# A change to a kernel

A Trainium2 kernel in raw Bass. Each change is traced through the code before it is run; then its result is given, and at the end why.

## The inputs

The reference program's inputs, by name, type and shape:

~~~text
x: float32 [32, 128, 128]
ctx_512: float32 [32, 128, 64]
g_xattn: float32 [1]
g_ffn: float32 [1]
L0_xattn_Wq: float32 [128, 1024]
L0_xattn_Wk: float32 [64, 1024]
L0_xattn_Wv: float32 [64, 1024]
L0_xattn_Wo: float32 [1024, 128]
L0_xattn_bo: float32 [128]
L0_ffn_gate_w: float32 [32, 128]
L0_ffn_gate_bias: float32 [32]
L0_ffn_expert_gate: float32 [32, 64, 128]
L0_ffn_expert_up: float32 [32, 64, 128]
L0_ffn_expert_down: float32 [32, 128, 64]
L0_ffn_shared_gate: float32 [128, 128]
L0_ffn_shared_up: float32 [128, 128]
L0_ffn_shared_down: float32 [128, 128]
~~~

## The kernel

This version passes the check below. Parts that the changes do not touch are left out, as marked.

~~~python
from contextlib import ExitStack
import concourse.bass as bass
from concourse import mybir
F32 = mybir.dt.float32
F32R = mybir.dt.float32r
BF16 = mybir.dt.bfloat16
I32 = mybir.dt.int32
ACT = mybir.ActivationFunctionType
ALU = mybir.AluOpType
AX_X = mybir.AxisListType.X
P = 128
NB = 32
D = 128
HEADS, HD, CD = 16, 64, 64
PAIRS = HEADS // 2
CB = 4
NCH = NB // CB
CT = CB * P
NE, EI = 32, 64
# ... lines 20 to 24 left out
WSTEP = WCOLS // NB
SCALE = float(HD) ** -0.5
# ... lines 27 to 38 left out
SLOTS = 6
# ... lines 40 to 51 left out
LATE = {NB - 2: 3, NB - 1: 12}
NORM_AT = {(8, 1): ((NB - 1, 0),), (9, 1): ((NB - 1, 1),)}
def build(nc, x, ctx_nat, ctx_t, g_xattn, g_ffn, wq_t, wk_t, wv_t, wo, bo, router_t, router_bias, experts, out):
    with ExitStack() as stack:
        def sb(name, shape, dt=F32):
            return stack.enter_context(nc.sbuf_tensor(name, shape, dt))
        def sem(name):
            return stack.enter_context(nc.semaphore(name))
        def raw(ap):
            return ap.bitcast(F32)
        def flat(ap, n):
            return ap.rearrange({3: "p a b -> p (a b)", 4: "p a b c -> p (a b c)"}[n])
        x_sb = sb("x_sb", [P, NB, D])
# ... lines 65 to 72 left out
        wq_pair, wk_diag, wv_diag, wo_pair = (
# ... lines 74 to 80 left out
        a_hi = sb("a_hi", [P, PAIRS, P], F32R)
        a_lo = sb("a_lo", [P, PAIRS, P], F32R)
# ... lines 83 to 92 left out
        mean_var = sb("mean_var", [P, 2, NB, 2])
        mean_var_now = sb("mean_var_now", [P, CB, 2])
        ln_small = sb("ln_small", [P, 8, 2 * CB])
        rstd = sb("rstd", [P, 2, NB])
# ... lines 97 to 115 left out
        tail = slice(WCOLS - 2 * 3 * CD, WCOLS)
        keys_hi, keys_lo = (w[:, tail].rearrange("p (s n) -> p s n", s=2) for w in (w_hi, w_lo))
        spare = sb("spare", [P, 2 * CB * NE])
        silu_low, risen = spare[:, 0:CB * NE], spare[:, CB * NE:2 * CB * NE]
        ln_large = spare[:, 0:8 * NB_SEAM].rearrange("p (k n) -> p k n", k=8)
        top_in_group = silu_low.rearrange("p (b g k) -> p b g k", b=CB, g=GROUPS)
        group_score = sb("group_score", [P, CB, GROUPS + 6])
        group_pick = sb("group_pick", [P, CB, 8])
        group_mask = sb("group_mask", [P, CB, GROUPS])
        masked = sb("masked", [P, CB, NE])
        expert_top = sb("expert_top", [P, CB, 8])
        expert_left = sb("expert_left", [P, CB, NE])
        weight = sb("weight", [P, CB, NE])
        weight_inv = sb("weight_inv", [P, CB])
        weight_rows = sb("weight_rows", [NE, CT])
        wbc = sb("wbc", [P, WBC_SLOTS, 2, CT])
        u_raw = (wbc[:, 0:2, :, :], wbc[:, 2:4, :, :], u_even, u_odd)
        rows_dram = nc.dram_tensor("rows_dram", (NCH, NE, CT), F32, kind="Internal").ap()
        inverse_dram = nc.dram_tensor("inverse_dram", (2, 2, 2 * CT), F32, kind="Internal").ap()
        bank = [stack.enter_context(nc.psum_tensor(f"bank{i}", [P, 512], F32)) for i in range(8)]
        scores_ps, ut_ps, small_ps = bank[0:2], bank[6], bank[7]
# ... lines 137 to 143 stand in the diff
        last_y_ps, last_out_ps = (y_ps[:, 0:CT // 2], route_ps[:, 0:CT // 2]), (misc_ps, gate_ps[1])
        x_in = [sem(f"x_in{n}") for n in range(NCH)]
        wqk_in = [sem("wqk_in0"), sem("wqk_in1")]
        wvo_in, small_in, router_in = sem("wvo_in"), sem("small_in"), sem("router_in")
        keys_in = [sem(f"keys_in{b}") for b in range(CB)]
        raw_in = [sem(f"raw_in{b}") for b in range(CB)]
        wraw_in = [sem("wraw_in0"), sem("wraw_in1")]
        maxrow_in = [sem("maxrow_in0"), sem("maxrow_in1")]
        result_free = sem("result_free")
        zeroed, const_step, const_ready = sem("zeroed"), sem("const_step"), sem("const_ready")
        neg_zeroed, neg_ready = sem("neg_zeroed"), sem("neg_ready")
        tanh_ready, bo_ready = sem("tanh_ready"), sem("bo_ready")
        fold_done, ahi_ready, alo_ready, c_ready = (
            sem("fold_done"), sem("ahi_ready"), sem("alo_ready"), sem("c_ready"))
        ln_step, xn_ready = [sem("ln_step"), sem("ln2_step")], sem("xn_ready")
        rstd_step, means_kept = [sem("rstd_step"), sem("rstd2_step")], sem("means_kept")
        newton_step = sem("newton_step")
        early_step, root_ready = sem("early_step"), sem("root_ready")
        xt_done, xhi_ready, xlo_ready = sem("xt_done"), sem("xhi_ready"), sem("xlo_ready")
        xt_begun, xhi_begun, xlo_begun = sem("xt_begun"), sem("xhi_begun"), sem("xlo_begun")
        g_done, ghi_ready, glo_ready = sem("g_done"), sem("ghi_ready"), sem("glo_ready")
# ... lines 165 to 195 left out
        def pairs_of(h):
            return slice(4 * h, 4 * h + 4)
        def rows(q):
            return slice(q * HD, q * HD + HD)
# ... lines 200 to 207 left out
        def halved(half):
            return slice(half * CT // 2, (half + 1) * CT // 2)
# ... lines 210 to 218 left out
        def rstd_level(seq, eng, which, n, batches, level):
# ... lines 220 to 225 left out
            if level == 0:
# ... lines 227 to 231 left out
                eng.tensor_scalar(w, variance, EPS, -0.5, ALU.add, ALU.mult).then_inc(stepped, 1)
# ... lines 233 to 236 left out
            elif level == 2:
                seq.wait_ge(stepped, base + 3)
                eng.tensor_scalar(first_guess, bits, GUESS_SCALE, None, ALU.mult).then_inc(stepped, 1)
            else:
                guesses = (first_guess, odd_guess, even_guess, rstd[:, which, batches])
                seq.wait_ge(stepped, base + level + 1)
                if newton_op == 0:
                    ins = eng.tensor_tensor(square, guesses[i], guesses[i], ALU.mult)
                elif newton_op == 1:
                    ins = eng.tensor_tensor(product, square, w, ALU.mult)
                elif eng is nc.vector:
                    ins = eng.scalar_tensor_tensor(guesses[i + 1], product, 1.5, guesses[i], ALU.add, ALU.mult)
                else:
                    eng.tensor_scalar(product, product, 1.5, None, ALU.add).then_inc(newton_step, 1)
                    seq.wait_ge(newton_step, i + 1)
                    ins = eng.tensor_tensor(guesses[i + 1], product, guesses[i], ALU.mult)
                ins.then_inc(stepped, 1)
# ... lines 254 to 257 left out
        def _(sp):
# ... lines 259 to 268 left out
            def load_max_row(t, parity, before):
                wait_first(maxt_ready, t + 1)
                wait_first(st_done, 4 * before + 4)
                for q in range(2):
                    sp.dma_start(raw(max_rows[q * HD:q * HD + 1, parity, :, :]),
                                 raw(max_t[q * PAIRS:(q + 1) * PAIRS, parity, :])).then_inc(maxrow_in[parity], 16)
# ... lines 275 to 292 left out
            def load_x(n):
                tiles = slice(CB * n, CB * n + CB)
                sp.dma_start(x_sb[:, tiles, :], x[:, tiles, :]).then_inc(x_in[n], 16)
            load_x(0)
            for h in range(2):
                sp.dma_start(wq_pair[:, pairs_of(h), :], wq_t[:, pairs_of(h), :]).then_inc(wqk_in[h], 16)
                if h == 0:
                    sp.wait_ge(zeroed, 1)
                for q in range(2):
                    load_diag(wk_diag, wk_t, q, pairs_of(h), wqk_in[h])
            load_raw(0, 0)
            sp.wait_ge(zeroed, 2)
            for q in range(2):
                load_diag(wv_diag, wv_t, q, slice(0, PAIRS), wvo_in)
            sp.dma_start(wo_pair, wo).then_inc(wvo_in, 16)
# ... lines 308 to 370 left out
            def load_unit_1():
                for q in range(2):
                    wait_first(norm_ready[q], NB - 2)
# ... lines 374 to 395 left out
            spread_sums(NB - 1, CB - 1)
# ... lines 397 to 400 left out
            store_inverse(NB - 1, (NB - 1) % 2)
            load_group(0, 2)
            for q in range(2):
                spread_inverse(NB - 1, (NB - 1) % 2, q)
# ... lines 405 to 407 left out
            for i in range(2):
                wait_first(result_ready, NCH + i)
                b = CB * (NCH - 1) + i * CB // 2
                sp.dma_start(out[:, b:b + CB // 2, :],
                             result[:, halved(i)].rearrange("p (b d) -> p b d", b=CB // 2)).then_inc(halves_out[i], 16)
# ... lines 413 to 416 left out
        def _(pool):
            nc.gpsimd.memset(wk_diag, 0.0).then_inc(zeroed, 1)
            nc.gpsimd.memset(wv_diag, 0.0).then_inc(zeroed, 1)
            nc.gpsimd.memset(ones_col[:], 1.0).then_inc(const_step, 1)
            nc.gpsimd.memset(ident[:], 0.0).then_inc(const_step, 1)
            nc.gpsimd.memset(raw(max_rows[:]), 0.0).then_inc(const_ready, 1)
# ... lines 423 to 429 left out
            def split_context(b, t, c):
# ... lines 431 to 433 left out
                nc.gpsimd.tensor_tensor(ctx_hi[:, b, :], ctx_raw[:, b, :], ones_col[:].broadcast_to([P, P]), ALU.mult)\
                    .then_inc(ctxhi_ready, 1)
                pool.wait_ge(ctxhi_ready, t + 1)
                nc.gpsimd.tensor_tensor(ctx_lo[:, b, :], ctx_raw[:, b, :], raw(ctx_hi[:, b, :]), ALU.subtract)\
                    .then_inc(ctx_ready, 1)
            def split_keys(b, t, c):
                pool.wait_ge(keys_in[b], 16 * c + 16)
                wait(pool, u_done, 4 * (t - 2) + 4)
                nc.gpsimd.tensor_tensor(keys_hi[:, b % 2, :], ctx_keys[:, b, :], ones_col[:].broadcast_to([P, 3 * CD]),
                                        ALU.mult).then_inc(keyshi_ready, 1)
                pool.wait_ge(keyshi_ready, t + 1 - HALVED_FROM)
                nc.gpsimd.tensor_tensor(keys_lo[:, b % 2, :], ctx_keys[:, b, :], raw(keys_hi[:, b % 2, :]), ALU.subtract)\
                    .then_inc(keyslo_ready, 1)
            def split_weights(slot, t, nth, contexts):
# ... lines 448 to 450 left out
                nc.gpsimd.tensor_tensor(w_hi[:, cols], w_raw[:, slot, :], ones_col[:].broadcast_to([P, WSTEP]),
                                        ALU.mult).then_inc(wsplit_hi, 1)
                pool.wait_ge(wsplit_hi, t + 1)
                nc.gpsimd.tensor_tensor(w_lo[:, cols], w_raw[:, slot, :], raw(w_hi[:, cols]), ALU.subtract)\
# ... lines 455 to 458 left out
                nc.gpsimd.tensor_tensor(tile, tile, bo_gated[:], ALU.add).then_inc(bias_added, 1)
            for b in range(CB):
                split_context(b, b, 0)
            pool.wait_ge(ctx_ready, CB)
            pool.wait_ge(const_ready, 6)
            def x2t_low(c, parity):
                pool.wait_ge(x2hi_ready, c + 1)
                nc.gpsimd.tensor_tensor(x2t_lo[:, parity, :], x2t[:], raw(x2t_hi[:, parity, :]), ALU.subtract)\
                    .then_inc(x2lo_ready, 1)
            def inverse_root(which, n, batches):
                for level in range(GUESS_LEVELS, RSTD_LEVELS):
                    rstd_level(pool, nc.gpsimd, which, n, batches, level)
            def attention(c, first, last):
                for b in range(CB):
                    t = CB * c + b
                    if not first and not last:
                        split_keys(b, t, c)
                    split_weights(b % 2, t, 2 * c + b // 2, NB if last else t + CB)
# ... lines 477 to 486 stand in the diff
                for u in range(UNITS - 2 if last else UNITS):
                    n = UNITS * c + u
                    pool.wait_ge(hidhi_ready, n + 1)
                    wait(pool, down_done, free_of(SLOTS, c, u))
                    nc.gpsimd.tensor_tensor(hid_lo[:, u % SLOTS, :], hid[:, u % HIDS, :], raw(hid_hi[:, u % SLOTS, :]),
                                            ALU.subtract).then_inc(hidlo_ready, 1)
                    if u == 4 and not last:
                        x2t_low(c + 1, 1 - parity)
            in_all_chunks(experts_low)
        @block.scalar
        def _(act):
            def xt_high(i):
                act.wait_ge(xt_done, i + 1)
                wait(act, g_done, 8 * i)
                nc.scalar.activation(xnt_hi[:], ut_ps[:], ACT.Copy).then_inc(xhi_ready, 1)
            def xt_high_half(half):
                act.wait_ge((xt_begun, xt_done)[half], 1)
                nc.scalar.activation(xnt_hi[:, halved(half)], xt_ps[half][:, halved(half)], ACT.Copy)\
                    .then_inc((xhi_begun, xhi_ready)[half], 1)
            def g_high(g, ring, banks=range(4), ps=g_ps):
                for j in banks:
                    act.wait_ge(g_done, 4 * g + j + 1)
                    wait(act, st_done, 8 * g - 8)
                    nc.scalar.activation(g_hi[:, ring, 2 * j:2 * j + 2, :],
                                         ps[j][:].rearrange("p (h n) -> p h n", h=2), ACT.Copy)\
                        .then_inc(ghi_ready, 1)
            def max_out(t, parity, loads_before):
                act.wait_ge(maxt_done, t + 1)
                wait(act, maxrow_in[parity], 32 * loads_before)
                nc.scalar.activation(max_t[:, parity, :], small_ps[0:HEADS, 0:P], ACT.Copy).then_inc(maxt_ready, 1)
            def u_out(t, slot, h, q):
                act.wait_ge(u_done, 4 * t + 2 * h + q + 1)
                if h == 0 and (not isinstance(t, int) or t >= CB):
                    act.wait_ge(norm_ready[q], t - CB + 1)
                held = slice(0, CD + 1 if q == 0 else P)
                nc.scalar.activation(u_raw[slot][held, q, h, :], u_ps[h][q][held, :], ACT.Copy).then_inc(u_ready, 1)
            def x2t_out(c, ps=misc_ps):
                act.wait_ge(xt_done, NCH + c + 1)
                wait(act, x2lo_ready, c)
                nc.scalar.activation(x2t[:], ps[:], ACT.Copy).then_inc(x2t_ready, 1)
            def x2t_high(c, parity):
                act.wait_ge(x2t_ready, c + 1)
                wait(act, up_done, UNITS * (c - 1))
                nc.scalar.activation(x2t_hi[:, parity, :], x2t[:], ACT.Copy).then_inc(x2hi_ready, 1)
            def sigmoid_high(c, ps=route_ps):
                act.wait_ge(logits_done, c + 1)
                nc.scalar.activation(ps[:, 3 * CB * NE:4 * CB * NE], ps[:, 0:CB * NE], ACT.Tanh, scale=0.5).then_inc(sig_ready, 1)
            def sigmoid_low(c, ps=route_ps):
# ... lines 535 to 551 stand in the diff
            act.wait_ge(small_in, 16 * 3)
# ... lines 553 to 561 stand in the diff
                                     early_ps[0][0][i][:].rearrange("p (h n) -> p h n", h=4),
                                     ACT.Copy, scale=tanh_g[:, 0:1]).then_inc(c_ready, 1)
            def exp_of(t, h, q):
                k = 2 * h + q
                act.wait_ge(st_done, 4 * t + k + 1)
                wait(act, u_done, 4 * t + k - 3)
                nc.scalar.activation(probs_t[:, k, :, :], st_ps[h][q][:].rearrange("p (h n) -> p h n", h=4), ACT.Exp)\
                    .then_inc(exp_ready, 1)
            def probs_high(t):
                act.wait_ge(exp_ready, 4 * t + 2)
                wait(act, u_done, 4 * t - 2)
                for q in range(2):
                    nc.scalar.activation(p_hi[q], probs_t[:, q, :, :].rearrange("p h n -> p (h n)"), ACT.Copy)\
                        .then_inc(phi_ready, 1)
            def attention(c, first, last):
                for b in range(CB):
                    t = CB * c + b
                    exp_of(t, 0, 0)
                    exp_of(t, 0, 1)
# ... lines 581 to 588 left out
                    if last and b == 1:
                        x2t_out(0, ut_ps)
# ... lines 591 to 597 left out
                    if last and b == 1:
                        sigmoid_high(0, ut_ps)
                    if b % 2 == 1 and not last:
                        g_high(2 * c + 2 + b // 2, b // 2)
# ... lines 602 to 605 left out
                    if last and b == 1:
                        sigmoid_low(0, ut_ps)
            def weights_out(c, ps=misc_ps):
                act.wait_ge(wt_done, c + 1)
                wait(act, rows_out, 16 * c)
                nc.scalar.activation(weight_rows[:], ps[0:NE, :], ACT.Copy).then_inc(wt_ready, 1)
            in_chunks(act, attention)
            weights_out(0, y_ps)
            def hidden_high(c, u):
                act.wait_ge(hid_ready, UNITS * c + u + 1)
                wait(act, down_done, free_of(SLOTS, c, u))
                nc.scalar.activation(hid_hi[:, u % SLOTS, :], hid[:, u % HIDS, :], ACT.Copy).then_inc(hidhi_ready, 1)
            def y_out(c):
                act.wait_ge(down_done, UNITS * (c + 1))
                nc.scalar.activation(y_t, y_ps[:], ACT.Copy).then_inc(yt_ready, 1)
            def last_y_out(half):
                if half == 0:
# ... lines 623 to 625 left out
                nc.scalar.activation(y_t[:, halved(half)], last_y_ps[half], ACT.Copy).then_inc(yt_ready, 1)
# ... lines 627 to 656 left out
        def _(dve):
# ... lines 658 to 683 left out
            def apply(which, t, batches=range(CB)):
                for b in batches:
                    nc.vector.tensor_scalar(xn[:, b, :], tile_of(t + b),
                                            mean_var[:, which, bass.ds(t + b, 1), 0], rstd[:, which, bass.ds(t + b, 1)],
                                            ALU.subtract, ALU.mult).then_inc(xn_ready, 1)
# ... lines 689 to 696 left out
            def xt_low(i):
                dve.wait_ge(xhi_ready, i + 1)
                nc.vector.tensor_tensor(xnt_lo[:], ut_ps[:], raw(xnt_hi[:]), ALU.subtract).then_inc(xlo_ready, 1)
            def xt_low_half(half):
                dve.wait_ge((xhi_begun, xhi_ready)[half], 1)
                nc.vector.tensor_tensor(xnt_lo[:, halved(half)], xt_ps[half][:, halved(half)], raw(xnt_hi[:, halved(half)]),
                                        ALU.subtract).then_inc((xlo_begun, xlo_ready)[half], 1)
            def g_low(g, ring, banks=range(4), ps=g_ps):
                for j in banks:
                    dve.wait_ge(ghi_ready, 4 * g + j + 1)
                    nc.vector.tensor_tensor(g_lo[:, ring, 2 * j:2 * j + 2, :],
                                            ps[j][:].rearrange("p (h n) -> p h n", h=2),
                                            raw(g_hi[:, ring, 2 * j:2 * j + 2, :]), ALU.subtract)\
                        .then_inc(glo_ready, 1)
# ... lines 711 to 717 left out
            def probs_low(t):
                for q in range(2):
                    dve.wait_ge(phi_ready, 2 * (t - HALVED_FROM) + q + 1)
                    wait(dve, u_done, 4 * (t - 1) + q + 1)
                    nc.vector.tensor_tensor(p_lo[q], probs_t[:, q, :, :].rearrange("p h n -> p (h n)"),
                                            raw(p_hi[q]), ALU.subtract).then_inc(plo_ready, 1)
# ... lines 724 to 727 left out
            def normalise(t, slot, q):
                dve.wait_ge(inverse_in[q], 16 * t + 16)
                wait(dve, attn_done, t - 1)
                nc.vector.tensor_tensor(u_t[rows(q), slot % 2, :, :].rearrange("p i n -> p (i n)"),
                                        u_raw[slot][rows(q), q, :, :].rearrange("p h n -> p (h n)"),
                                        inverse_bc[rows(q), :, :].rearrange("p h n -> p (h n)"), ALU.mult)\
                    .then_inc(norm_ready[q], 1)
            def normalise_half(t, slot, q, h):
                dve.wait_ge(inverse_in[q], 16 * t + 16)
                wait(dve, attn_done, t - 1)
                ins = nc.vector.tensor_tensor(u_t[rows(q), slot % 2, pairs_of(h), :].rearrange("p i n -> p (i n)"),
                                              u_raw[slot][rows(q), q, h, :], inverse_bc[rows(q), h, :], ALU.mult)
                if h == 1:
                    ins.then_inc(norm_ready[q], 1)
# ... lines 742 to 746 left out
            def step(ins):
                ins.then_inc(route_step, 1)
# ... lines 749 to 767 left out
            def sigmoid_high(c):
# ... lines 769 to 773 left out
                step(nc.vector.tensor_scalar(risen, quarter(3), 0.5, 0.5, ALU.mult, ALU.add))
            def sigmoid_low(c):
                so_far(c)
                step(nc.vector.tensor_tensor(quarter(1), silu_low, quarter(1), ALU.mult))
            def sigmoid_rise(c):
                so_far(c)
                step(nc.vector.tensor_tensor(risen, risen, quarter(1), ALU.subtract))
            def sigmoid_risen(c):
                so_far(c)
                step(nc.vector.scalar_tensor_tensor(risen, quarter(0), -1.0, risen, ALU.is_gt, ALU.mult))
# ... lines 784 to 813 left out
            def mask_experts(c):
                so_far(c)
                step(nc.vector.tensor_tensor(
                    flat(masked[:], 3).rearrange("p (b e) -> p b e", e=GE),
                    quarter(3).rearrange("p (b e) -> p b e", e=GE),
                    flat(group_mask[:], 3).unsqueeze(2).broadcast_to([P, CB * GROUPS, GE]), ALU.mult))
# ... lines 820 to 827 left out
            def picked_scores(c):
                so_far(c)
                step(nc.vector.scalar_tensor_tensor(quarter(0), flat(expert_left[:], 3), PICKED,
                                                    quarter(2), ALU.is_equal, ALU.mult))
# ... lines 832 to 840 left out
            def weights_of(c):
# ... lines 842 to 844 left out
                nc.vector.scalar_tensor_tensor(weight[:], by_tile(quarter(0)), ROUTED_SCALING,
                                               weight_inv[:].unsqueeze(2).broadcast_to([P, CB, NE]),
                                               ALU.mult, ALU.mult).then_inc(weight_ready, 1)
# ... lines 848 to 853 left out
                    level(0)
            nc.vector.memset(c_pair[:, 0:4, :], 0.0).then_inc(warm_ready, 1)
            nc.vector.memset(raw(neg_ones[:]), 0.0).then_inc(neg_zeroed, 1)
            dve.wait_ge(neg_zeroed, 1)
            for q in range(2):
                nc.vector.memset(raw(neg_ones[q * HD:q * HD + 1, :]), -1.0).then_inc(neg_ready, 1)
            chunk_stats(0)
            variance = mean_var[:, 0, 0:CB, 1]
            nc.vector.tensor_scalar(early_v, variance, EPS, None, ALU.add).then_inc(early_step, 1)
            nc.vector.tensor_scalar(early_w, variance, EPS, -0.5, ALU.add, ALU.mult).then_inc(early_step, 1)
            dve.wait_ge(root_ready, 1)
            nc.vector.reciprocal(early_guess, early_root).then_inc(early_step, 1)
            dve.wait_ge(early_step, 3)
            nc.vector.tensor_tensor(early_square, early_guess, early_guess, ALU.mult).then_inc(early_step, 1)
            dve.wait_ge(early_step, 4)
            nc.vector.tensor_tensor(early_product, early_square, early_w, ALU.mult).then_inc(early_step, 1)
            dve.wait_ge(early_step, 5)
            nc.vector.scalar_tensor_tensor(rstd[:, 0, 0:CB], early_product, 1.5, early_guess, ALU.add, ALU.mult)\
# ... lines 872 to 889 stand in the diff
            g_low(1, 1, range(4), bank)
            chunk_stats_begin(1)
            for h in range(2):
                for q in range(2):
                    take_max(1, 1, h, q, early_ps[1][h])
            dve.wait_ge(router_in, 32)
            dve.wait_ge(const_ready, 6)
            chunk_stats_end(1)
            def take_maxima(t, parity, h):
                for q in range(2):
                    take_max(t, parity, h, q)
            def first_attention():
                for b in range(CB):
                    take_maxima(b + 2, b % 2, 0)
                    if b == 0:
                        for level in range(GUESS_LEVELS):
                            rstd_level(dve, nc.vector, 0, 1, slice(CB, 2 * CB), level)
                    else:
                        chunk_stats(STATS_AT[b][0])
                    take_maxima(b + 2, b % 2, 1)
                    if b == 0:
                        for level in range(GUESS_LEVELS, RSTD_LEVELS):
                            rstd_level(dve, nc.vector, 0, 1, slice(CB, 2 * CB), level)
# ... lines 913 to 916 left out
                    if b == CB - 1:
                        residual(0)
                        chunk_stats(STATS_AT[b][1])
                        for level in range(GUESS_LEVELS):
                            rstd_level(dve, nc.vector, 0, 2, slice(2 * CB, NB), level)
# ... lines 922 to 925 left out
                    if b % 2 == 1:
                        g_low(2 + b // 2, b // 2)
# ... lines 928 to 931 left out
            def last_attention():
                for b in range(CB):
                    t = NB - CB + b
# ... lines 935 to 937 left out
                    if b == 0:
                        for level in range(GUESS_LEVELS):
                            rstd_level(dve, nc.vector, 1, 0, slice(0, NB_SEAM), level)
# ... lines 941 to 944 left out
                    if b == 0:
                        for level in range(GUESS_LEVELS, RSTD_LEVELS):
                            rstd_level(dve, nc.vector, 1, 0, slice(0, NB_SEAM), level)
# ... lines 948 to 970 left out
                    if b == 1:
                        route_levels[0](0, ut_ps)
# ... lines 973 to 979 left out
            def steady_attention(c):
                for b in range(CB):
# ... lines 982 to 996 left out
                    if b % 2 == 1:
                        normalise_half(t - 2, (b - 2) % CB, 1, 0)
                        g_low(2 * c + 2 + b // 2, b // 2)
# ... lines 1000 to 1006 left out
            residual(NB - 3)
            normalise(NB - 2, CB - 2, 0)
            invert(NB - 1, (NB - 1) % 2)
            normalise(NB - 2, CB - 2, 1)
            def levels_at(c, parity, u, place, first, last):
# ... lines 1012 to 1018 left out
                if c == 1 and place == 1:
                    if u == 1:
                        for b in range(CB):
                            batch_stats(NB - CB + b, b)
                    if u == 2:
                        for b in range(CB):
                            batch_mean(NB - CB + b, b)
                        keep_means(NB - CB)
                    if 3 <= u < 3 + RSTD_LEVELS:
                        rstd_level(dve, nc.vector, 1, 1, slice(NB_SEAM, NB), u - 3)
# ... lines 1029 to 1034 left out
            def result_of(c, half=None):
                cols, batches = slice(0, CT), slice(CB * c, CB * c + CB)
                if half is not None:
                    cols, batches = halved(half), slice(CB * c + half * CB // 2, CB * c + (half + 1) * CB // 2)
                dve.wait_ge(y_done, c + 1 + (half or 0))
                dve.wait_ge(result_free, 16 * c + 16)
                nc.vector.scalar_tensor_tensor(
                    result[:, cols], (misc_ps if half is None else last_out_ps[half])[:, cols], tanh_g[:, 1:2],
                    x_sb[:, batches, :].rearrange("p b d -> p (b d)"), ALU.mult, ALU.add)\
                    .then_inc(result_ready, 1)
            def gate_up(c, u):
# ... lines 1046 to 1048 left out
                if u == 0:
                    wait(dve, hidlo_ready, free_of(HIDS, c, u))
                    nc.vector.tensor_tensor(hid[:, u % HIDS, :], silu_g[:, u % 2, :], up_ps[u % UPS][:], ALU.mult)\
                        .then_inc(hid_ready, 1)
                else:
                    nc.vector.tensor_tensor(up_ps[u % UPS][:], silu_g[:, u % 2, :], up_ps[u % UPS][:], ALU.mult)\
                        .then_inc(gated_ready, 1)
            def weigh_hidden(c, u):
# ... lines 1057 to 1063 left out
                nc.vector.tensor_tensor(hid[:, u % HIDS, :], up_ps[u % UPS][:], wbc[:, group % WBC_SLOTS, i, :],
                                        ALU.mult).then_inc(hid_ready, 1)
# ... lines 1066 to 1081 left out
            for u in (UNITS - 2, UNITS - 1):
                dve.wait_ge(hidhi_ready, UNITS * (NCH - 1) + u + 1)
                nc.vector.tensor_tensor(hid_lo[:, u % SLOTS, :], hid[:, u % HIDS, :], raw(hid_hi[:, u % SLOTS, :]),
                                        ALU.subtract).then_inc(last_lo_ready, 1)
# ... lines 1086 to 1088 left out
        def _(pe):
# ... lines 1090 to 1092 left out
                nc.tensor.matmul(ps, wl, xh, start=False, stop=False)
                return nc.tensor.matmul(ps, wh, xl, start=False, stop=stop)
            def transpose_norm(n, ps):
                pe.wait_ge(xn_ready, CB * n + CB)
                for i in range(CB):
                    ins = nc.tensor.transpose(ps[:, i * P:(i + 1) * P], xn[:, i, :], ident[:])
                ins.then_inc(xt_done, 1)
            def transpose_half(half):
                pe.wait_ge(xn_ready, 2 * half + 2)
                for i in range(2 * half, 2 * half + 2):
                    ins = nc.tensor.transpose(xt_ps[half][:, i * P:(i + 1) * P], xn[:, i, :], ident[:])
                ins.then_inc((xt_begun, xt_done)[half], 1)
            def g_project(ring, chunk, bank_free, banks=range(4), ps=bank):
                if bank_free is None:
                    pe.wait_ge(xlo_begun, 1)
                else:
                    pe.wait_ge(xlo_ready, chunk + 1)
                for j in banks:
# ... lines 1111 to 1118 stand in the diff
                        ins = split_product(ps[j][:, i * 2 * P:(i + 1) * 2 * P],
                                            (a_hi[:, p, :], a_lo[:, p, :]), (xnt_hi[:, cols], xnt_lo[:, cols]))
                    ins.then_inc(g_done, 1)
            def max_scores(t, b, nth, h, ps=scores_ps):
                pe.wait_ge(ghi_ready, 4 * nth + 2 * h + 2)
                if ps is scores_ps:
                    if b % 2 == 0 and h == 0:
                        pe.wait_ge(glo_ready, 4 * nth + 2)
                    wait(pe, max_ready, 4 * t - 2 if h == 0 and isinstance(t, int) and t == 2 else 4 * t + 2 * h)
                pe.wait_ge(ctx_ready, t + 1)
                cols = slice((b % 2) * P, (b % 2 + 1) * P)
                for i in range(4):
                    for q in range(2):
                        ins = nc.tensor.matmul(ps[q][:, i * P:(i + 1) * P],
                                               g_hi[rows(q), (b // 2) % 2, 4 * h + i, cols], ctx_hi[rows(q), b % CB, :],
                                               start=True, stop=True)
                        if i == 3:
                            ins.then_inc(smax_done, 1)
# ... lines 1137 to 1141 left out
            def scores(t, b, nth, h, loads, projections):
                if h == 0:
                    pe.wait_ge(maxrow_in[b % 2], 32 * loads)
                    pe.wait_ge(glo_ready, 4 * (nth if projections is None else projections - 1) + 4)
                wait(pe, u_ready, 4 * t + 2 * h - 2)
                cols = slice((b % 2) * P, (b % 2 + 1) * P)
# ... lines 1148 to 1159 left out
            def weigh_halves(t, b, q):
# ... lines 1161 to 1163 left out
                cols = slice(0, CD + 1) if q == 0 else slice(CD, 3 * CD)
# ... lines 1165 to 1174 left out
                keys = ctx_keys[:, b, 0:CD + 1] if q == 0 else ctx_keys[:, b, CD:3 * CD]
                nc.tensor.matmul(u_ps[h][q][0:CD + 1 if q == 0 else P, :], keys,
                                 probs_t[:, k, :, :].rearrange("p i n -> p (i n)"), start=True, stop=True).then_inc(u_done, 1)
            def route(c, ps):
                pe.wait_ge(x2t_ready, c + 1)
                for i in range(CB):
                    ins = nc.tensor.matmul(ps[:, i * NE:(i + 1) * NE], x2t[:, i * P:(i + 1) * P], router_w[:],
                                           start=True, stop=True)
                ins.then_inc(logits_done, 1)
            def transpose_weights(c, ps):
                pe.wait_ge(weight_ready, c + 1)
                for i in range(CB):
                    ins = nc.tensor.transpose(ps[0:NE, i * P:(i + 1) * P], weight[:, i, :], ident[:])
                ins.then_inc(wt_done, 1)
            def project_out(t, parity, maxima, ps=small_ps[:, D:2 * D]):
                for q in range(2):
                    pe.wait_ge(norm_ready[q], t + 1)
                pe.wait_ge(maxt_ready, maxima)
# ... lines 1193 to 1202 stand in the diff
                    nc.tensor.matmul(ps[:], weights[:, 0, :], weights[:, 0:4, :], start=True, stop=True)
# ... lines 1204 to 1226 stand in the diff
            def attention(c, first, last):
                for b in range(CB):
                    t = CB * c + b
                    nth = 2 * c + b // 2
                    projections = {0: 2 * c + 2, 2: None if last else 2 * c + 3}.get(b)
                    if first and b == 0:
                        scores(0, 0, 0, 0, 1, projections)
                        max_scores(2, 2, 1, 0)
                        pe.wait_ge(c_ready, 2)
                        transpose_max(1, 1)
                        scores(0, 0, 0, 1, 1, None)
                        max_scores(2, 2, 1, 1)
                    else:
                        if not (last and b >= 2):
                            max_scores(t + 2, b + 2, nth + 1, 0)
                        scores(t, b, nth, 0, nth + 1, projections)
# ... lines 1243 to 1249 stand in the diff
                        transpose_norm(c + 2, scores_ps[1])
# ... lines 1251 to 1256 stand in the diff
                        else:
                            weigh_halves(t, b, q)
                    if not (last and b >= 2):
                        transpose_max(t + 2, b % 2)
                    if last and b == 1:
                        route(0, ut_ps)
                    if b % 2 == 1 and not last:
                        g_project(b // 2, c + 1, ((max_ready, 4 * (t + 2) + 3), (u_ready, 4 * t)), range(4), g_ps)
                    for q in range(2):
                        weigh(t, b, 1, q, c + 1)
            pe.wait_ge(neg_ready, 2)
            in_chunks(pe, attention)
# ... lines 1269 to 1275 stand in the diff
            x2_halves = [(x2t_hi[:, i, :], x2t_lo[:, i, :]) for i in range(2)]
            def down(c, u):
                n = UNITS * c + u
                if n >= UNITS * NCH - 2:
                    pe.wait_ge(last_lo_ready, n - (UNITS * NCH - 3))
                else:
                    pe.wait_ge(hidlo_ready, n + 1)
                if u == 0:
                    wait(pe, yt_ready, c)
                halves_of = [(slice(0, CT), y_ps[:])]
                if c == NCH - 1:
                    halves_of = [(halved(i), last_y_ps[i]) for i in range(2)]
                for i, (cols, ps) in enumerate(halves_of):
                    ins = split_product(ps, weight_halves(2, u), (hid_hi[:, u % SLOTS, cols], hid_lo[:, u % SLOTS, cols]),
                                        start=u == 0, stop=u == UNITS - 1)
                    if n == UNITS * NCH - 1 and i == 0:
                        ins.then_inc(last_half_done, 1)
                ins.then_inc(down_done, 1)
            def transpose_y(c, half=None):
                pe.wait_ge(yt_ready, c + 1 + (half or 0))
                ps = misc_ps if half is None else last_out_ps[half]
                for i in range(CB) if half is None else range(half * CB // 2, (half + 1) * CB // 2):
                    ins = nc.tensor.transpose(ps[:, i * P:(i + 1) * P], y_t[:, i * P:(i + 1) * P], ident[:])
                ins.then_inc(y_done, 1)
            def experts_of(c, parity, first, last):
                for u in range(UNITS):
                    if u == 0:
# ... lines 1303 to 1308 stand in the diff
                    split_product(up_ps[u % UPS][:], weight_halves(1, u), x2_halves[parity]).then_inc(up_done, 1)
                    if first and u == LAG:
                        pe.wait_ge(wt_ready, 1)
                    if u >= LAG:
                        if not (last and u >= UNITS + LAG - LAST_LAG):
                            down(c, u - LAG)
                    elif not first:
                        down(c - 1, UNITS - LAG + u)
                    if u == 0 and first:
                        pe.wait_ge(x2t_ready, 2)
                    for t, at in LATE.items():
                        if first and u == at - 1:
                            pe.wait_ge(x2_ready, t)
                            project_out(t, t % 2, NB, misc_ps[:, 0:D])
                    if u == UNITS - 1 and c + 2 < NCH:
                        pe.wait_ge(wt_ready, c + 2)
                        transpose_norm(NCH + c + 2, misc_ps)
                    if routed_at(c, u, 1):
                        pe.wait_ge(weight_ready, c + 1)
                        if first:
                            pe.wait_ge(u_ready, 4 * NB)
# ... lines 1330 to 1336 left out
                    if u == WEIGHTS_AT and not last:
                        if first:
                            pe.wait_ge(x2_ready, NB)
# ... lines 1340 to 1342 left out
            pe.wait_ge(wsplit_ready, NB)
# ... lines 1344 to 1348 left out
def kernel(x, ctx_512, g_xattn, g_ffn, L0_xattn_Wq, L0_xattn_Wk, L0_xattn_Wv, L0_xattn_Wo, L0_xattn_bo,
# ... lines 1350 to 1365 left out
    arrays = {
        "x": lay(np.asarray(x).transpose(1, 0, 2)), "ctx_nat": lay(ctx.transpose(1, 0, 2)), "ctx_t": lay(np.tile(ctx.reshape(NB * P, CD).T, (2, 1))),
# ... lines 1368 to 1373 left out
    ins = [nc.dram_tensor(n, a.shape, F32, kind="ExternalInput").ap() for n, a in arrays.items()]
    out = nc.dram_tensor("out", (P, NB, D), F32, kind="ExternalOutput").ap()
    build(nc, *ins, out)
    r = run_bass_kernel_spmd(nc, [arrays], core_ids=[0])
    return lay(np.asarray(r.results[0]["out"]).transpose(1, 0, 2))
~~~

## The check

Each version is built for the chip and then run in the instruction-level simulator with its race detector on. The run must end, and the outputs must be finite and agree with the reference within bounds. A version can fail by a data race, a semaphore race, a deadlock, NaN or inf, wrong values, a read of memory that it has not written, or a refusal by the build. The simulator fills memory that was never written with NaN and refuses most reads of bytes that still belong to an earlier tile.

## Change 1, to the kernel above

~~~diff
--- before.py
+++ after.py
@@ -137,7 +137,7 @@
         st_ps = (bank[2:4], bank[4:6])
         u_ps = st_ps
         g_ps = (bank[0], bank[1], bank[6], bank[2])
-        fold_ps = (bank[0], bank[2])
+        fold_ps = bank[0:4]
         xt_ps = bank[6:8]
         early_ps = ((bank[6:8], bank[4:6]), (bank[0:2], bank[4:6]))
         gate_ps, up_ps, route_ps, y_ps, misc_ps = bank[0:2], bank[2:5], bank[5], bank[6], bank[7]
@@ -477,10 +477,10 @@
                     add_bias(t, c)
                     if last and b == 2:
                         x2t_low(0, 0)
+                    if first and b == CB - 1:
+                        inverse_root(0, 2, slice(2 * CB, NB))
                     if not last:
                         split_context(b, t + CB, c + 1)
-                if first:
-                    inverse_root(0, 2, slice(2 * CB, NB))
             pool.wait_ge(bo_ready, 1)
             in_chunks(pool, attention)
             def experts_low(c, parity, first, last):
@@ -535,17 +535,18 @@
                 act.wait_ge(route_step, steps_before(c) + 1)
                 nc.scalar.activation(silu_low, ps[:, CB * NE:2 * CB * NE], ACT.Silu if c > 0 else ACT.Exp)\
                     .then_inc(sig_ready, 1)
-            def a_high(i):
-                act.wait_ge(fold_done, i + 1)
-                half = slice(4 * i, 4 * i + 4)
-                nc.scalar.activation(a_hi[:, half, :], fold_ps[i][:].rearrange("p (h n) -> p h n", h=4), ACT.Copy,
+            def a_high(j):
+                act.wait_ge(fold_done, j // 2 + 1)
+                nc.scalar.activation(a_hi[:, 2 * j:2 * j + 2, :],
+                                     fold_ps[j][:, 0:2 * P].rearrange("p (h n) -> p h n", h=2), ACT.Copy,
                                      scale=SCALE).then_inc(ahi_ready, 1)
             act.wait_ge(early_step, 1)
             nc.scalar.activation(early_root, early_v, ACT.Sqrt).then_inc(root_ready, 1)
             nc.scalar.activation(tanh_g[:], early_v[:, 0:2], ACT.Tanh)
             a_high(0)
             xt_high_half(0)
-            a_high(1)
+            for j in range(1, 4):
+                a_high(j)
             g_high(0, 0, range(2), bank)
             xt_high_half(1)
             g_high(0, 0, range(2, 4), bank)
@@ -553,9 +554,9 @@
             nc.scalar.activation(tanh_g[:], gates[:], ACT.Tanh).then_inc(tanh_ready, 1)
             act.wait_ge(tanh_ready, 1)
             nc.scalar.activation(bo_gated[:], bo_bc[:], ACT.Copy, scale=tanh_g[:, 0:1]).then_inc(bo_ready, 1)
-            g_high(1, 1, range(3), bank)
+            g_high(1, 1, range(2), bank)
             max_out(0, 0, 0)
-            g_high(1, 1, range(3, 4), bank)
+            g_high(1, 1, range(2, 4), bank)
             for i in range(2):
                 act.wait_ge(fold_done, i + 3)
                 nc.scalar.activation(c_pair[:, 4 * i:4 * i + 4, :],
@@ -872,18 +873,20 @@
                 .then_inc(rstd_step[0], RSTD_STEPS)
             dve.wait_ge(rstd_step[0], RSTD_STEPS)
             apply(0, 0, range(2))
-            def a_low(i):
-                dve.wait_ge(ahi_ready, i + 1)
-                half = slice(4 * i, 4 * i + 4)
-                nc.vector.scalar_tensor_tensor(a_lo[:, half, :], fold_ps[i][:].rearrange("p (h n) -> p h n", h=4), SCALE,
-                                               raw(a_hi[:, half, :]), ALU.mult, ALU.subtract).then_inc(alo_ready, 1)
+            def a_low(j):
+                dve.wait_ge(ahi_ready, j + 1)
+                nc.vector.scalar_tensor_tensor(a_lo[:, 2 * j:2 * j + 2, :],
+                                               fold_ps[j][:, 0:2 * P].rearrange("p (h n) -> p h n", h=2), SCALE,
+                                               raw(a_hi[:, 2 * j:2 * j + 2, :]), ALU.mult, ALU.subtract)\
+                    .then_inc(alo_ready, 1)
             a_low(0)
             xt_low_half(0)
+            for j in range(1, 4):
+                a_low(j)
             apply(0, 0, range(2, 4))
-            a_low(1)
-            g_low(0, 0, range(2), bank)
+            g_low(0, 0, range(1), bank)
             xt_low_half(1)
-            g_low(0, 0, range(2, 4), bank)
+            g_low(0, 0, range(1, 4), bank)
             for h in range(2):
                 for q in range(2):
                     take_max(0, 0, h, q, early_ps[0][h])
@@ -1111,8 +1114,7 @@
                     if bank_free is not None:
                         s, value = bank_free[j // 2]
                         wait(pe, s, value + j % 2)
-                    if j % 2 == 0:
-                        pe.wait_ge(alo_ready, j // 2 + 1)
+                    pe.wait_ge(alo_ready, j + 1)
                     for i in range(2):
                         p = 2 * j + i
                         cols = slice(ring * 2 * P, (ring + 1) * 2 * P)
@@ -1193,10 +1195,12 @@
                 for p in range(PAIRS):
                     ins = nc.tensor.matmul(ps, u_t[:, parity, p, :], c_pair[:, p, :], start=p == 0, stop=p == PAIRS - 1)
                 ins.then_inc(attn_done, 1)
-            def fold(left, right, i, ps):
+            def fold(left, right, i, banks):
                 for j in range(4):
                     p = 4 * i + j
-                    ins = nc.tensor.matmul(ps[:, j * P:(j + 1) * P], left[:, p, :], right[:, p, :], start=True, stop=True)
+                    each = 4 // len(banks)
+                    ins = nc.tensor.matmul(banks[j // each][:, j % each * P:(j % each + 1) * P], left[:, p, :],
+                                           right[:, p, :], start=True, stop=True)
                 ins.then_inc(fold_done, 1)
             def keep_busy(products, weights, ps):
                 for _ in range(products):
@@ -1204,23 +1208,24 @@
             pe.wait_ge(warm_ready, 1)
             keep_busy(WARM_UP, c_pair, small_ps)
             pe.wait_ge(wqk_in[0], 16 * 3)
-            fold(wq_pair, wk_diag, 0, fold_ps[0])
+            fold(wq_pair, wk_diag, 0, fold_ps[0:2])
             pe.wait_ge(const_ready, 6)
             transpose_half(0)
             pe.wait_ge(wqk_in[1], 16 * 3)
-            fold(wq_pair, wk_diag, 1, fold_ps[1])
-            g_project(0, 0, None, range(2))
+            fold(wq_pair, wk_diag, 1, fold_ps[2:4])
+            g_project(0, 0, None, range(3))
             transpose_half(1)
-            g_project(0, 0, None, range(2, 4))
+            g_project(0, 0, None, range(3, 4))
             pe.wait_ge(xlo_ready, 1)
             max_scores(0, 0, 0, 0, early_ps[0][0])
             max_scores(0, 0, 0, 1, early_ps[0][1])
-            g_project(1, 0, ((glo_ready, 1), (glo_ready, 3)))
+            g_project(1, 0, ((glo_ready, 1), (glo_ready, 3)), range(3))
             transpose_max(0, 0)
+            g_project(1, 0, ((glo_ready, 1), (glo_ready, 3)), range(3, 4))
             pe.wait_ge(wvo_in, 16 * 3)
-            fold(wv_diag, wo_pair, 0, early_ps[0][0][0])
+            fold(wv_diag, wo_pair, 0, early_ps[0][0][0:1])
             pe.wait_ge(maxt_ready, 1)
-            fold(wv_diag, wo_pair, 1, early_ps[0][0][1])
+            fold(wv_diag, wo_pair, 1, early_ps[0][0][1:2])
             pe.wait_ge(glo_ready, 4 + 2)
             max_scores(1, 1, 0, 0, early_ps[1][0])
             max_scores(1, 1, 0, 1, early_ps[1][1])
@@ -1243,7 +1248,7 @@
                         scores(t, b, nth, 1, nth + 1, None)
                         if not (last and b >= 2):
                             max_scores(t + 2, b + 2, nth + 1, 1)
-                    if b == 1:
+                    if b == 1 and (first or last):
                         transpose_norm(c + 1, ut_ps)
                     if last and b == CB - 1:
                         pe.wait_ge(max_ready, 4 * NB)
@@ -1251,6 +1256,8 @@
                         pe.wait_ge(x2_ready, t - 3)
                     if not (first and b < 3):
                         project_out(t - 3, (b + 1) % 2, t + 1 if last and b == CB - 1 else t + 2)
+                    if b == 1 and not first and not last:
+                        transpose_norm(c + 1, ut_ps)
                     for q in range(2):
                         if first or last:
                             weigh(t, b, 0, q, c + 1)
@@ -1269,7 +1276,6 @@
             pe.wait_ge(u_ready, 4 * NB - 2)
             pe.wait_ge(x2_ready, NB - 3)
             project_out(NB - 3, (NB - 3) % 2, NB)
-            transpose_weights(0, y_ps)
             def weight_halves(kind, u):
                 cols = slice(kind * FW + u * P, kind * FW + (u + 1) * P)
                 return w_hi[:, cols], w_lo[:, cols]
@@ -1303,6 +1309,8 @@
                         pe.wait_ge(x2lo_ready, c + 1)
                     wait(pe, silu_ready, free_of(2, c, u))
                     split_product(gate_ps[u % 2][:], weight_halves(0, u), x2_halves[parity]).then_inc(gate_done, 1)
+                    if first and u == 0:
+                        transpose_weights(0, y_ps)
                     if first and u == 2:
                         pe.wait_ge(u_ready, 4 * NB)
                     wait(pe, hid_ready, free_of(UPS, c, u))
~~~

### Trace

1. Hunks in order.
 - `fold_ps = bank[0:4]`: the first folds use four banks instead of banks 0 and 2.
 - Pool: `inverse_root(0, 2, ...)` moves from after the first chunk's loop to b = 3, ahead of `split_context(3, 7, 1)`.
 - ACT: `a_high(j)` has four trips of two pairs; semaphores fold_done and ahi_ready. The order around `xt_high_half(0)` changes.
 - ACT: `g_high(1, 1, ...)` is split 2+2 around `max_out(0, 0, 0)` instead of 3+1.
 - DVE: `a_low(j)` has four trips, `apply` of tiles 2 and 3 follows them, and g_low is split 1+3.
 - PE: `pe.wait_ge(alo_ready, j + 1)` for every bank.
 - PE: `fold` takes a list of banks.
 - PE start: g_project split 3+1 twice, around `transpose_half(1)` and `transpose_max(0, 0)`; the value folds get one-bank lists.
 - PE steady chunks: `transpose_norm(c + 1, ut_ps)` at b = 1 moves behind `project_out`.
 - PE: `transpose_weights(0, y_ps)` moves behind the first gate product.

2. Fold layout. With two banks, `each = 4 // 2 = 2`. For i = 0: j = 0,1 go to bank 0 columns 0:128 and 128:256; j = 2,3 go to bank 1. For i = 1, pairs 4,5 go to bank 2 and 6,7 to bank 3. `a_high(j)` reads `fold_ps[j][:, 0:2 * P]` into pairs 2j and 2j+1, so bank j holds exactly those pairs. All 256 columns are written. Waits: `fold_done, j // 2 + 1` gives 1, 1, 2, 2; the increment is on the last matmul of each fold, and the Trainium skill states that matmuls complete in program order. With a one-element list, `each = 4`, index 0, columns j*P: the old layout. `bank` is a list, so `early_ps[0][0][0:1]` is a list.

3. Can g_project overwrite a fold bank that is still being read? Bank j is read by `a_high(j)` (ACT), then by `a_low(j)` (DVE), which waits ahi_ready j+1 and increments alo_ready. g_project bank j waits alo_ready j+1 before writing it. j = 0: 1; j = 1: 2; j = 3: 4. The same wait covers operands `a_hi[:, p, :]` and `a_lo[:, p, :]` for p = 2j, 2j+1. The old wait at even j only would have been too weak for banks 1 and 3; the new line closes it. ACT on bank 1 beside DVE on bank 0 is two different banks, so there is no PSUM collision. `a_low` has one PSUM tensor and one SBUF tensor, which is legal.

4. Start-up order, looked at for a cycle. PE: fold 0, transpose_half(0), fold 1, g banks 0-2, transpose_half(1), g bank 3. ACT: a_high(0), xt_high_half(0), a_high(1..3), g_high banks 0,1, xt_high_half(1), g_high banks 2,3. DVE: apply(0,1), a_low(0), xt_low_half(0), a_low(1..3), apply(2,3), g_low bank 0, xt_low_half(1), g_low banks 1-3.
 PE bank 0 needs xlo_begun 1 and alo 1, both ahead of any wait on PE's g products. transpose_half(1) needs xn_ready 4; DVE reaches it after alo 4, which needs ahi 4 and thus fold_done 2, already issued. ACT's xt_high_half(1) sits after g_done 2; PE gives 3 before the transpose. DVE g_low bank 0 needs ghi 1, which comes from g_done 1. No cycle.

5. Does g bank 3 of ring 0 now read columns that transpose_half(1)'s successors are writing? Ring 0 reads xnt columns 0:256; `xt_high_half(1)` and `xt_low_half(1)` write 256:512. They are disjoint. transpose_half(1) writes bank 7, used before only by the warm-up on the same engine.

6. Ring 1. `((glo_ready, 1), (glo_ready, 3))` with `value + j % 2` gives 1, 2, 3, 4, so each bank is overwritten after its g_low. Both calls wait xlo_ready 1 again, harmlessly. g_done rises to 7, then transpose_max(0, 0) runs, then g_done reaches 8. ACT: g_high waits 5, 6, then max_out waits maxt_done 1, then 7, 8. Could ACT block PE? PE needs glo 3 for bank 2 and the maxima for the transpose; DVE runs g_low(0) and the four take_max before g_low(1, 1), so none needs ACT's late copies. transpose_max's own waits are left out; its operands come from take_max, already ahead.
 The folds into banks 6 and 7 still follow transpose_max, and the second still follows `maxt_ready, 1`. `max_scores(1, 1, 0, 0, ...)` writes banks 0,1 after glo 6, and g bank 3 is not touched there. c_pair's waits of fold_done 3 and 4 still match the two value folds.

7. Pool. inverse_root needs DVE's guess levels, issued in first_attention at b = 3 after residual(0). Does anything on that path need split_context for t = 7, now behind it? PE in chunk 0 reaches `max_scores(5, ...)`, which waits `ctx_ready, t + 1` = 6; four initial splits plus those for t = 4 and 5 meet it. residual(0) needs project_out(0), issued by PE at b = 3. PE first needs ctx_ready 8 in chunk 1, at max_scores(7). So Pool can wait without a cycle. The Newton levels keep their `rstd_step` and `newton_step` waits. split_context's slot wait is left out but travels with the function. The SP lines that could wait on ctx 7 are left out; nothing printed ties them to DVE's statistics.

8. Steady b = 1. project_out(t-3) now stands ahead of transpose_norm. It waits norm_ready t-2 and maxt_ready t+2. Could those depend on this transpose? DVE's steady step t handles `normalise_half(t - 2, ...)`, so t-3 belongs to the previous step; the code after the loop starting at NB-2 agrees. maxt_ready t+2 means max_out up to t+1, whose transpose_max was issued in the previous step. The exact place of max_out in the ACT loop is left out. The weigh calls and the g_project waiting xlo_ready c+2 both still follow transpose_norm. project_out writes bank 7, the transpose bank 6. xt_done keeps its order of increments.

9. Moved transpose_weights. It still waits weight_ready 1 before writing bank 6, where routing values sat in ut_ps. ACT's weights_out(0, y_ps) waits wt_done 1 before the expert work. PE must first pass `wsplit_ready, NB` and x2lo_ready 1 and issue a gate product. silu_ready at u = 0 is not a bound on the first trip. x2lo_ready 1 comes from Pool's `x2t_low(0, 0)` in last b = 2, which waits x2hi_ready; ACT's call of x2t_high is among left-out lines, but Pool calls the consumer inside the attention. wsplit NB comes from Pool's last split, ahead of its last add_bias. Whether SP waits wt_ready before any weight load is left out; the printed tail loads group 2 and spreads inverses after the attention, not raw weights.

10. Did weight_ready protect the gate's bank? Gate u = 0 writes bank 0, whose last maxima are covered by `pe.wait_ge(max_ready, 4 * NB)`. Bank 1 at u = 1 follows `x2t_ready, 2`, still after u = 0. up_ps[0] is bank 2, drained by u_ready 4*NB-2. The first down into y_ps waits `wt_ready, 1` at u = LAG, after the transpose at u = 0. If LAG were 0 the transpose would still come first in the text.

11. Weighing. No printed line gives a race, a wrong index or a cycle. The riskiest new access is g_project into banks 1 and 3 beside the fold readers, closed by `pe.wait_ge(alo_ready, j + 1)`; the remaining doubt is a cycle through the left-out ACT and SP lines around transpose_weights and transpose_norm. The forecast is a pass.

Verdict before the run: it passes the check (chance of passing: 85 in 100).

### Result

The version passed the check. It also gave the right result on a Trainium2 chip.

## Why change 1 passed

A near version failed with a data race:

~~~text
PsumBankConflict: PSUM bank conflict (core 0): DVE READ(bank0) and the earlier Activation READ(bank0) both use PSUM bank 0, partitions 0-31, and nothing orders them: the earlier instruction is Activation instruction #5 and engine DVE is only synchronized with Activation instructions through #3.
Prior Instruction I-1617 : ACT Activation wait:S[fold_done]>=1 out=[dt.float32r@a_hi_set+256:[[1024, 128], [1, 256]]] in=[dt.float32@bank0_set+256:[[512, 128], [1, 256]], 0, 0.125, 0] func=ActivationFunctionType.Copy  update:S[ahi_ready]++1
[cut]
~~~

From that version to this one (the hunks that bear on the fault; one other is left out):

~~~diff
--- before.py
+++ after.py
@@ -138,5 +138,5 @@
         u_ps = st_ps
         g_ps = (bank[0], bank[1], bank[6], bank[2])
-        fold_ps = (bank[0], bank[2])
+        fold_ps = bank[0:4]
         xt_ps = bank[6:8]
         early_ps = ((bank[6:8], bank[4:6]), (bank[0:2], bank[4:6]))
@@ -539,5 +539,5 @@
                 act.wait_ge(fold_done, j // 2 + 1)
                 nc.scalar.activation(a_hi[:, 2 * j:2 * j + 2, :],
-                                     fold_ps[j // 2][:, halved(j % 2)].rearrange("p (h n) -> p h n", h=2), ACT.Copy,
+                                     fold_ps[j][:, 0:2 * P].rearrange("p (h n) -> p h n", h=2), ACT.Copy,
                                      scale=SCALE).then_inc(ahi_ready, 1)
             act.wait_ge(early_step, 1)
@@ -877,5 +877,5 @@
                 dve.wait_ge(ahi_ready, j + 1)
                 nc.vector.scalar_tensor_tensor(a_lo[:, 2 * j:2 * j + 2, :],
-                                               fold_ps[j // 2][:, halved(j % 2)].rearrange("p (h n) -> p h n", h=2), SCALE,
+                                               fold_ps[j][:, 0:2 * P].rearrange("p (h n) -> p h n", h=2), SCALE,
                                                raw(a_hi[:, 2 * j:2 * j + 2, :]), ALU.mult, ALU.subtract)\
                     .then_inc(alo_ready, 1)
@@ -1196,8 +1196,10 @@
                     ins = nc.tensor.matmul(ps, u_t[:, parity, p, :], c_pair[:, p, :], start=p == 0, stop=p == PAIRS - 1)
                 ins.then_inc(attn_done, 1)
-            def fold(left, right, i, ps):
+            def fold(left, right, i, banks):
                 for j in range(4):
                     p = 4 * i + j
-                    ins = nc.tensor.matmul(ps[:, j * P:(j + 1) * P], left[:, p, :], right[:, p, :], start=True, stop=True)
+                    each = 4 // len(banks)
+                    ins = nc.tensor.matmul(banks[j // each][:, j % each * P:(j % each + 1) * P], left[:, p, :],
+                                           right[:, p, :], start=True, stop=True)
                 ins.then_inc(fold_done, 1)
             def keep_busy(products, weights, ps):
@@ -1207,9 +1209,9 @@
             keep_busy(WARM_UP, c_pair, small_ps)
             pe.wait_ge(wqk_in[0], 16 * 3)
-            fold(wq_pair, wk_diag, 0, fold_ps[0])
+            fold(wq_pair, wk_diag, 0, fold_ps[0:2])
             pe.wait_ge(const_ready, 6)
             transpose_half(0)
             pe.wait_ge(wqk_in[1], 16 * 3)
-            fold(wq_pair, wk_diag, 1, fold_ps[1])
+            fold(wq_pair, wk_diag, 1, fold_ps[2:4])
             g_project(0, 0, None, range(3))
             transpose_half(1)
~~~

The place most likely to break is PSUM bank 0 at start-up, where ACT and DVE now work in half-fold steps. The rule comes from the message and the Trainium skill's PSUM page: two engines may not touch one bank and the same partitions unordered, two reads included.

The near version read `fold_ps[j // 2][:, halved(j % 2)]` with `fold_ps = (bank[0], bank[2])`, so trips 0 and 1 both read bank 0. ACT's `a_high(1)` waits only `fold_done, j // 2 + 1`, that is 1, which is already met. DVE's `a_low(0)` waits `ahi_ready, j + 1`, also 1. Nothing orders the two reads. The message names ACT's read at `bank0_set+256` with `a_hi_set+256`, which is trip 1; the DVE instruction is cut off, but DVE is synchronized only through Activation instruction #3. With the square root as #1, the printed ACT order makes #3 `a_high(0)` and #5 `a_high(1)`, so the DVE read is `a_low(0)`.

Here `fold_ps = bank[0:4]` and `fold_ps[j][:, 0:2 * P]` give each trip its own bank, and `fold` writes it with `each = 2`. Within a bank, `dve.wait_ge(ahi_ready, j + 1)` puts DVE's read after ACT's, and `pe.wait_ge(alo_ready, j + 1)` puts the projection's write after both. The kernel before the change read a whole bank per trip, with the same ahi_ready handshake.

The trace in hindsight. The forecast was right. Step 3 decided it: its line that ACT on bank 1 beside DVE on bank 0 is two different banks is the difference from the near version, and it closes the later write with alo_ready.

Step 4's ACT order, "a_high(0), xt_high_half(0), a_high(1..3), g_high banks 0,1", was recounted and matches the code. Step 3 is incomplete: the old wait would have been too weak for bank 2 as well, where `j // 2 + 1` gives 2 and `a_low(2)` brings alo_ready to 3. Steps 6, 7, 8 and 9 leaned on left-out lines: transpose_max's waits, split_context's slot wait, max_out's place in the loop, x2t_high's call and SP's loads. The pass settles their doubt about a cycle for this version.

To carry over. When a hand-over between two engines reading PSUM is cut into smaller pieces, check that pieces in flight together lie in different banks (or quadrants) or are ordered, even if both engines only read.
